# A change to a kernel

A Trainium2 kernel in raw Bass. Each change is traced through the code before it is run; then its result is given, and at the end why.

## The inputs

From the reference program:

~~~python
kernel_name = 'mk_prb_d1_jaxref_r4_10e0ce'
~~~

The reference program's inputs, by name, type and shape:

~~~text
L0_attn_x: float32 [2, 2048, 256]
L0_attn_W_in: float32 [256, 1024]
L0_attn_conv_w: float32 [512, 4]
L0_attn_conv_b: float32 [512]
L0_attn_W_x: float32 [512, 96]
L0_attn_W_dt: float32 [64, 512]
L0_attn_b_dt: float32 [512]
L0_attn_A_log: float32 [512, 16]
L0_attn_D: float32 [512]
L0_attn_W_out: float32 [512, 256]
L0_ffn_ln1_g: float32 [256]
L0_ffn_ln1_b: float32 [256]
L0_ffn_ln2_g: float32 [256]
L0_ffn_ln2_b: float32 [256]
L0_ffn_wq: float32 [256, 256]
L0_ffn_bq: float32 [256]
L0_ffn_wk: float32 [256, 256]
L0_ffn_bk: float32 [256]
L0_ffn_wv: float32 [256, 256]
L0_ffn_bv: float32 [256]
L0_ffn_wo: float32 [256, 256]
L0_ffn_bo: float32 [256]
L0_ffn_gate_w: float32 [256, 8]
L0_ffn_gate_b: float32 [8]
L0_ffn_w1: float32 [8, 256, 1024]
L0_ffn_b1: float32 [8, 1024]
L0_ffn_w2: float32 [8, 1024, 256]
L0_ffn_b2: float32 [8, 256]
~~~

## The kernel

This version passes the check below. Parts that the changes do not touch are left out, as marked.

~~~python
from contextlib import ExitStack
import concourse.bass as bass
from concourse import mybir
ALU = mybir.AluOpType
ACT = mybir.ActivationFunctionType
AX = mybir.AxisListType
F32 = mybir.dt.float32
BF16 = mybir.dt.bfloat16
I32 = mybir.dt.int32
ds = bass.ds
P = 128
BANK = 512
EPS = 1e-5
HEADS = 16
HD = 16
GH = 4
VW = HD + 1
STACK = 6 * HD
Q_PARTS = [0, 0, 1, 0, 2, 1]
K_PARTS = [0, 1, 0, 2, 0, 1]
MT = 256
class Place:
    def __init__(self, nc, ctx, phase):
        self.nc, self.ctx, self.phase = nc, ctx, phase
    def sb(self, name, shape, dt=F32):
        return self.ctx.enter_context(self.nc.sbuf_tensor(f"{self.phase}_{name}", shape, dt))
    def ps(self, name, shape, dt=F32):
        return self.ctx.enter_context(self.nc.psum_tensor(f"{self.phase}_{name}", shape, dt))
    def sem(self, name):
        return self.ctx.enter_context(self.nc.semaphore(f"{self.phase}_{name}"))
class Chain:
    def __init__(self, eng, sem):
        self.eng, self.sem, self.base, self.n = eng, sem, 0, 0
    def at(self, base):
        self.base, self.n = base, 0
    def step(self, ins):
        self.n += 1
        ins.then_inc(self.sem, 1)
        self.eng.wait_ge(self.sem, self.base + self.n)
# ... lines 40 to 46 left out
def make_identity(pool, ident, sem):
    pool.memset(ident[:, :], 0.0).then_inc(sem, 1)
    pool.wait_ge(sem, 1)
    pool.affine_select(out=ident[:, :], in_=ident[:, :], compare_op=ALU.not_equal, fill=1.0,
                       base=0, pattern=[[-1, P]], channel_multiplier=1).then_inc(sem, 1)
def rstd_steps(dve, chain, var, root, r, tmp, var_ready, root_ready, n):
    dve.wait_ge(root_ready, n)
    dve.wait_ge(var_ready, n)
    chain.step(dve.reciprocal(r, root))
    chain.step(dve.tensor_tensor(tmp, r, r, ALU.mult))
    chain.step(dve.tensor_tensor(tmp, tmp, var, ALU.mult))
    chain.step(dve.tensor_scalar(tmp, tmp, -0.5, 1.5, ALU.mult, ALU.add))
    chain.step(dve.tensor_tensor(r, r, tmp, ALU.mult))
def phase_project(nc, x, g1, b1, wq, bq, wk, bk, wv, bv, xn_d, xnT_d, parts_d, v_d, batches):
    T, C = x.shape
    KC = C // P
    TG = BANK // P
    NB = T // batches // BANK
    GB = HEADS // GH
    assert NB % 2 == 0
    with ExitStack() as ctx:
        m = Place(nc, ctx, "proj")
        X = [m.sb(f"x{s}", [P, TG, C]) for s in range(2)]
        HN = [m.sb(f"hn{s}", [P, TG, C]) for s in range(2)]
        ST = m.sb("stats", [P, TG, 6])
        MV = m.sb("meanvar", [P, TG, 2])
        V, ROOT, R, TMP = (m.sb(n, [P, TG]) for n in ("var", "root", "rstd", "tmp"))
# ... lines 74 to 76 left out
        WQK = m.sb("wqk", [P, 2, KC, C])
# ... lines 78 to 80 left out
        ONE = m.sb("one", [1, P])
        ident = m.sb("ident", [P, P])
# ... lines 83 to 85 left out
        VS = [m.sb(f"vs{n}", [P, HEADS, VW]) for n in range(2)]
        pT = [m.ps(f"pT{n}", [P, BANK]) for n in range(4)]
        pQ = [m.ps(f"pQ{n}", [P, BANK]) for n in range(2)]
        pV = [m.ps(f"pV{n}", [P, BANK]) for n in range(2)]
        w_in = m.sem("w_in")
        id_ready = m.sem("id_ready")
# ... lines 92 to 127 left out
        with nc.Block() as block:
            @block.gpsimd
            def _(pool):
                make_identity(pool, ident, id_ready)
                def load_x(c, s):
                    pool.dma_start(X[s][:, :, :], x[ds(c * BANK, BANK), :].rearrange("(t p) c -> p t c", p=P)
# ... lines 134 to 147 left out
                def body(c, u, s, b, cb, left):
                    if left >= 1:
                        scale(c + 1, 1 - s)
                    if left >= 2:
# ... lines 152 to 156 left out
            def _(sp):
# ... lines 158 to 165 left out
                def store_xn(c, u, s):
                    sp.wait_ge(xn_done, c * TG + TG)
                    sp.dma_start(xn_d[ds(c * BANK, BANK), :].rearrange("(t p) c -> p t c", p=P),
                                 X[s][:, :, :]).then_inc(xn_out[s], 16)
                store_xn(0, 0, 0)
                def body(c, u, s, b, cb, left):
                    sp.wait_ge(turned_sb[0], c * KC + 2 * KC)
                    sp.sem_inc(waited_sp, 1)
                    sp.dma_start(xnT_d[:, ds(c * BANK, BANK)].rearrange("(k p) t -> p k t", p=P),
                                 TR[s][0][:, :, :]).then_inc(xnT_out[s], 16)
                    if left >= 1:
                        store_xn(c + 1, u + s, 1 - s)
                    for r in range(4):
                        qk, k = divmod(r, KC)
                        sp.wait_ge(qk_low, c * 4 + (r + 1))
                        sp.sem_inc(waited_sp, 1)
# ... lines 182 to 184 left out
                    for t in range(TG):
                        sp.wait_ge(v_sb, c * TG + (t + 3))
                        sp.dma_start(v_d[ds(b * GB, GB), ds(cb * BANK + t * P, P), :]
                                     .rearrange("g t x -> t g x"), VS[t % 2][:, :, :]
# ... lines 189 to 197 left out
            def _(pe):
                for s in range(2):
                    pe.sem_inc(rows_used[s], 1)
                pe.wait_ge(w_in, 16 * 8)
                pe.wait_ge(id_ready, 2)
                pe.wait_ge(ones_ready, 3)
                def body(c, u, s, b, cb, left):
                    for n in range(2):
# ... lines 206 to 209 left out
                        for k in range(KC):
                            pe.wait_ge(turned_sb[n], c * KC + (k + 1))
                            for t in range(TG):
                                mm = pe.transpose(pT[2 * n + k][:, t * P:(t + 1) * P],
                                                  (X, HN)[n][s][:, t, k * P:(k + 1) * P], ident[:, :])
                            mm.then_inc(turned[n], 1)
                    pe.wait_ge(turned_sb[1], c * KC + 2 * KC)
                    pe.sem_inc(rows_used[s], 1)
                    for r in range(4):
                        qk, k = divmod(r, KC)
                        pe.wait_ge(qk_hi, c * 4 + (r + 1))
                        for kk in range(KC):
                            mm = pe.matmul(pQ[r % 2][:, :], WQK[:, qk, kk, k * P:(k + 1) * P],
                                           TR[s][1][:, kk, :], start=(kk == 0), stop=(kk == KC - 1))
                        mm.then_inc(qk_ps, 1)
# ... lines 225 to 233 left out
            def _(act):
                act.sem_inc(turned_sb[0], KC)
                act.sem_inc(qk_hi, 2)
                act.sem_inc(v_sb, 2)
                for s in range(2):
                    act.sem_inc(xnT_out[s], 16)
                    act.sem_inc(parts_out[s], 16)
                    act.sem_inc(v_out[s], 16)
# ... lines 242 to 248 left out
                def body(c, u, s, b, cb, left):
                    act.wait_ge(xnT_out[s], u * 16 + 16)
                    for k in range(KC):
                        act.wait_ge(turned[0], c * KC + (k + 1))
                        act.copy(TR[s][0][:, k, :], pT[k][:, :]).then_inc(turned_sb[0], 1)
                    for r in range(4):
                        qk, k = divmod(r, KC)
                        if r % 2 == 0 and left >= 1:
                            root(c + 1, r // 2)
                        act.wait_ge(qk_ps, c * 4 + (r + 1))
                        act.wait_ge(qk_r, c * 4 + (r + 1))
                        act.activation(QF[r % 2][:, :], pQ[r % 2][:, :], ACT.Identity,
                                       bias=BQK[:, qk, k:k + 1]).then_inc(qk_f, 1)
                        act.wait_ge(parts_out[r % 2], c * 32 + (16 * (r // 2) + 16))
                        act.activation(QP[r % 2][:, 0, :], pQ[r % 2][:, :], ACT.Identity,
                                       bias=BQK[:, qk, k:k + 1]).then_inc(qk_hi, 1)
                    for t in range(TG):
                        act.wait_ge(v_ps, c * TG + (t + 1))
                        act.wait_ge(v_out[t % 2], c * 32 + (16 * (t // 2) + 16))
                        act.copy(VS[t % 2][:, :, 0:HD],
                                 pV[t % 2][:, 0:C].rearrange("p (h d) -> p h d", d=HD)).then_inc(v_sb, 1)
                chunks(act, body)
            @block.vector
            def _(dve):
                dve.sem_inc(turned_sb[1], KC)
                dve.sem_inc(qk_r, 2)
                dve.memset(ONE[:, :], 1.0).then_inc(ones_ready, 1)
                for n in range(2):
                    dve.memset(VS[n][:, :, HD:VW], 1.0).then_inc(ones_ready, 1)
                chain = Chain(dve, norm_s)
                def variance(c, s, n):
                    for t in range(TG):
                        chain.mark(dve.bn_stats(ST[:, t, :], X[s][:, t, :]))
                    chain.join()
                    dve.sem_inc(waited_v, 1)
                    for t in range(TG):
                        chain.mark(dve.bn_aggr(MV[:, t, :], ST[:, t, :]))
                    chain.join()
                    dve.tensor_scalar(V[:, :], MV[:, :, 1], EPS, None, ALU.add).then_inc(var_ready, 1)
                def normalise(c, s, n):
                    rstd_steps(dve, chain, V[:, :], ROOT[:, :], R[:, :], TMP[:, :],
                               var_ready, root_ready, c * 2 + (n + 1))
                    for t in range(TG):
                        ins = dve.tensor_scalar((X, HN)[n][s][:, t, :], X[s][:, t, :], MV[:, t, 0:1],
                                                R[:, t:t + 1], ALU.subtract, ALU.mult)
                        if n == 0:
                            ins.then_inc(xn_done, 1)
                    if n == 1:
                        ins.then_inc(hn_raw, 1)
                def norm(c, u, s, part):
                    if part == 0:
                        dve.wait_ge(x_in[s], u * 16 + 16)
                        variance(c, s, 0)
                    if part == 1:
                        normalise(c, s, 0)
                        dve.wait_ge(xn_done, c * TG + TG)
                        variance(c, s, 1)
                    if part == 2:
                        dve.wait_ge(rows_used[s], u + 1)
                        normalise(c, s, 1)
                for part in range(3):
                    norm(0, 0, 0, part)
                PER = chain.n
                def body(c, u, s, b, cb, left):
                    chain.at(c * PER + PER)
                    if left >= 1:
                        norm(c + 1, u + s, 1 - s, 0)
                    for k in range(KC):
                        dve.wait_ge(turned[1], c * KC + (k + 1))
                        dve.tensor_copy(TR[s][1][:, k, :], pT[2 + k][:, :]).then_inc(turned_sb[1], 1)
                    for r in range(4):
                        n = r % 2
                        if n == 0 and left >= 1:
                            norm(c + 1, u + s, 1 - s, r // 2 + 1)
                        dve.wait_ge(qk_f, c * 4 + (r + 1))
                        dve.wait_ge(qk_hi, c * 4 + (r + 3))
                        dve.tensor_tensor(QR[n][:, :], QF[n][:, :], QP[n][:, 0, :], ALU.subtract
                                          ).then_inc(qk_r, 1)
                        dve.wait_ge(qk_r, c * 4 + (r + 3))
                        dve.tensor_copy(QP[n][:, 1, :], QR[n][:, :]).then_inc(qk_mid, 1)
                        dve.wait_ge(qk_mid, c * 4 + (r + 1))
                        dve.tensor_tensor(QP[n][:, 2, :], QR[n][:, :], QP[n][:, 1, :], ALU.subtract
                                          ).then_inc(qk_low, 1)
                chunks(dve, body)
def phase_attention(nc, parts_d, v_d, oraw_d, slots_d, batches):
    L = parts_d.shape[3]
    QC = L // BANK
    KT = L // P
    QT = BANK // P
    GC = GH * HD
# ... lines 339 to 344 stand in the diff
    LOADS = 13
    SLOTS, ZR = slots_d.shape[0], 16 * P
    assert RING % QC == 0 and NI % RING == 0 and SM_KT * KT == NSM
    with ExitStack() as ctx:
        m = Place(nc, ctx, "attn")
        KS = [m.sb(f"ks{s}", [P, GH, L], BF16) for s in range(RING)]
        QS = [m.sb(f"qs{s}", [P, GH, BANK], BF16) for s in range(RING)]
        VS = [m.sb(f"vs{s}", [P, KT, GH, VW]) for s in range(RING)]
        PR = [m.sb(f"pr{n}", [P, 2, BANK]) for n in range(4)]
        OE = [m.sb(f"oe{n}", [P, BANK]) for n in range(2)]
# ... lines 355 to 388 stand in the diff
            return i * (RING // QC) + s // QC, s % QC, s, i
        def bodies(eng, body):
            if NI > RING:
                with eng.Fori(0, NI // RING - 1) as i:
                    for s in range(RING):
                        body(i, s, 9)
            for s in range(RING):
                body(NI // RING - 1, s, RING - 1 - s)
        with nc.Block() as block:
            @block.sync
            def _(sp):
                def load(i, s):
                    g, qc, slot, _ = where(i, s)
                    for a in range(6):
                        rows = slice(a * HD, (a + 1) * HD)
                        sp.dma_start(QS[slot][rows, :, :],
                                     parts_d[0, Q_PARTS[a]][ds(g * GC, GC), qc * BANK:(qc + 1) * BANK]
                                     .rearrange("(h c) t -> c h t", c=HD)).then_inc(ops_in[slot], 16)
                        sp.dma_start(KS[slot][rows, :, :],
                                     parts_d[1, K_PARTS[a]][ds(g * GC, GC), :]
                                     .rearrange("(h c) t -> c h t", c=HD)).then_inc(ops_in[slot], 16)
                    sp.dma_start(VS[slot][:, :, :, :],
                                 v_d[ds(g, 1), :, :].rearrange("g (k p) x -> p (g k) x", p=P)
# ... lines 412 to 422 stand in the diff
                    load(0, s)
                max_rows(0, 0)
                sp.wait_ge(zeroed, 1)
                for r in range(0, SLOTS, ZR):
                    k = min(ZR, SLOTS - r) // P
                    sp.dma_start(slots_d[r:r + k * P, :].rearrange("(t p) c -> p t c", p=P),
                                 ZERO[:, :].unsqueeze(1).to_broadcast([P, k, slots_d.shape[1]])
                                 ).then_inc(slots_out, 16)
                def body(i, s, left):
                    if left >= 3:
                        sp.wait_ge(pv_done, i * (RING * KT) + (s * KT + 2))
                        load(i, s + 3)
                    if left >= 1:
                        max_rows(i, s + 1)
                    sp.wait_ge(o_sb, i * RING + (s + 3))
                    sp.dma_start(oraw_d[ds(i * RING + s, 1), :, :].rearrange("i p q -> p (i q)"),
                                 OE[s % 2][:, :]).then_inc(o_out[s % 2], 16)
                bodies(sp, body)
                sp.wait_ge(slots_out, 16 * -(-SLOTS // ZR))
                for n in range(2):
# ... lines 443 to 450 stand in the diff
            @block.tensor
            def _(pe):
                def scores_max(i, s, n0, n1):
                    _, _, slot, use = where(i, s)
                    for n in range(n0, n1):
                        head, rest = divmod(n, QT * QC)
# ... lines 457 to 474 stand in the diff
                        mm = pe.matmul(pS[pair][:, h, :],
                                       KS[slot][0:STACK_M, 2 * pair + h, kt * P:(kt + 1) * P],
                                       QS[slot][0:STACK_M, 2 * pair + h, :], start=True, stop=True)
# ... lines 478 to 493 stand in the diff
                scores(0, 0, 0, 1)
                def body(i, s, left):
                    for kt in range(KT):
                        n = kt * SM_KT
                        ahead = [(i, s, kt + 1)] if kt + 1 < KT else [(i, s + 1, 0)] if left >= 1 else []
                        for pair in range(2):
                            if ahead:
                                scores(*ahead[0], pair)
                            if left >= 2:
                                scores_max(i, s + 2, n + pair * SM_KT // 4, n + (pair + 1) * SM_KT // 4)
# ... lines 504 to 511 stand in the diff
                def copy_out(i, s):
# ... lines 513 to 519 stand in the diff
                    for kt in range(KT):
                        act.wait_ge(pv_done, i * (RING * KT) + (s * KT + kt + 1))
                        for pair in range(2):
                            act.wait_ge(s_ps, i * (RING * 2 * KT) + (s * 2 * KT + kt * 2 + pair + 1))
                            act.activation(PR[2 * (kt % 2) + pair][:, :, :], pS[pair][:, :, :], ACT.Exp,
                                           scale=HD ** -0.5).then_inc(p_sb, 1)
                        if kt == 0:
                            copy_out(i, s)
                bodies(act, body)
                copy_out(NI // RING - 1, RING)
# ... lines 530 to 550 stand in the diff
                    chain.step(dve.tensor_tensor(MR[:, :], MN[:, :], MS[:, 0, :], ALU.subtract))
# ... lines 552 to 559 stand in the diff
                maxima(0, 1, 0, NSM)
# ... lines 561 to 572 stand in the diff
    DI = w_out.shape[0]
    N = a_log.shape[1] // (DI // P)
    R = w_dt.shape[0]
    KC, JT = C // P, DI // P
    NCH = T // BANK
    CB = NCH // batches
    QN = 4
    NQ = N // QN
    TG = BANK // P
    TAPS = conv_w.shape[1] // JT
    NPS = 2 * JT + 1 + JT
    assert NCH % 2 == 0 and CB % 2 == 0 and NQ == 4 and JT == 4
    with ExitStack() as ctx:
        m = Place(nc, ctx, "mamba")
        WIN = m.sb("win", [P, KC, 2 * DI])
        WX = m.sb("wx", [P, JT, R + 2 * N])
        WDT = m.sb("wdt", [R, DI])
        WOUT = m.sb("wout", [P, JT, C])
        CW = m.sb("cw", [P, JT, TAPS])
        CBI = m.sb("cb", [P, JT])
        BDT = m.sb("bdt", [P, JT])
        AN = m.sb("an", [P, JT, N])
        DS = m.sb("ds", [P, JT])
        MK = m.sb("mk", [P, NCH])
        ident = m.sb("ident", [P, P])
        HS = m.sb("hs", [P, JT, N])
        CR = m.sb("cr", [P, JT, TAPS - 1])
        XT = [m.sb(f"xt{s}", [P, KC, BANK]) for s in range(2)]
        XC = m.sb("xc", [P, JT, BANK + TAPS - 1])
        XV = m.sb("xv", [P, JT, BANK])
        XS = [m.sb(f"xs{s}", [P, JT, BANK]) for s in range(2)]
        GT = [m.sb(f"gt{s}", [P, JT, BANK]) for s in range(2)]
        DT = [m.sb(f"dt{s}", [P, JT, BANK]) for s in range(2)]
        U = [m.sb(f"u{s}", [P, JT, BANK]) for s in range(2)]
        DR = m.sb("dr", [R + 2 * N, BANK])
        BQ = [m.sb(f"bq{n}", [P, 2, QN, BANK]) for n in range(2)]
        DA = [m.sb(f"da{n}", [P, QN, BANK]) for n in range(2)]
        DB = [m.sb(f"db{n}", [P, QN, BANK]) for n in range(2)]
        H = [m.sb(f"h{n}", [P, QN, BANK]) for n in range(2)]
        Z = m.sb("z", [P, JT, BANK])
        MO = m.sb("mo", [P, TG, C])
        E = XC[:, :, TAPS - 1:TAPS - 1 + BANK]
        pY = [m.ps(f"pY{j}", [P, BANK]) for j in range(JT)]
        pP = [m.ps(f"pP{n}", [P, BANK]) for n in range(2)]
        pW = [m.ps(f"pW{n}", [P, BANK]) for n in range(2)]
        w_ld = m.sem("w_ld")
        id_ready = m.sem("id_ready")
        ready = m.sem("ready")
        a_ready = m.sem("a_ready")
        xt_in = [m.sem(f"xt_in{s}") for s in range(2)]
        p_ps = m.sem("p_ps")
        p_sb = m.sem("p_sb")
        steps_s = m.sem("steps")
        conv_done = m.sem("conv_done")
        cr_kept = m.sem("cr_kept")
        xc_free = m.sem("xc_free")
        xs_done = m.sem("xs_done")
        bc_out = m.sem("bc_out")
        bc_there = m.sem("bc_there")
        b_in = [m.sem(f"b_in{n}") for n in range(2)]
        c_in = [m.sem(f"c_in{n}") for n in range(2)]
        e_done = m.sem("e_done")
        dt_part = m.sem("dt_part")
        dt_done = m.sem("dt_done")
        u_done = m.sem("u_done")
        da_done = m.sem("da_done")
        db_done = m.sem("db_done")
        scanned = m.sem("scanned")
        hs_kept = m.sem("hs_kept")
        hc_done = m.sem("hc_done")
        y_done = m.sem("y_done")
        z_raw = m.sem("z_raw")
        z_done = m.sem("z_done")
        w_ps = m.sem("w_ps")
        w_sb = m.sem("w_sb")
        mo_out = m.sem("mo_out")
        UNITS = NQ * JT
        def bodies(eng, body):
            body(0, 0, 0, True, NCH == 1, NCH > 2)
            looped = max(0, (NCH - 3) // 2)
# ... lines 653 to 658 left out
        with nc.Block() as block:
            @block.sync
            def _(sp):
# ... lines 662 to 673 left out
                def load_rows(c, q, n, done):
                    rows = bc_d[ds(c, 1), n * N + q * QN:n * N + (q + 1) * QN, :]
                    sp.dma_start(BQ[q % 2][:, n, :, :],
                                 rows.rearrange("c n t -> c (n t)").to_broadcast([P, QN * BANK])
                                 ).then_inc(done[q % 2], 16)
                def load_b(c, q):
                    if q == 0:
                        sp.wait_ge(bc_out, c * 16 + 16)
                        sp.sem_inc(bc_there, 1)
# ... lines 683 to 722 left out
            def _(pool):
                pool.sem_inc(db_done, 8)
                make_identity(pool, ident, id_ready)
# ... lines 726 to 743 left out
                def body(c, u, s, first, last, more):
                    for k in range(UNITS):
                        q, j = divmod(k, JT)
# ... lines 747 to 760 left out
            def _(act):
                act.wait_ge(w_ld, 16 * 9)
                act.activation(AN[:, :, :], AN[:, :, :], ACT.Exp).then_inc(a_ready, 1)
                def bank(s, n):
                    return pP[(s + n) % 2]
                def conv_in(c, s, tiles=range(JT)):
                    act.wait_ge(xc_free, c + 1)
                    for j in tiles:
                        act.wait_ge(p_ps, c * NPS + (j + 1))
                        act.copy(XC[:, j, TAPS - 1:], bank(s, j)[:, :])
                        act.activation(XV[:, j, :], bank(s, j)[:, :], ACT.Identity,
# ... lines 772 to 776 left out
                def gate_out(c, s, tiles=range(JT)):
                    for j in tiles:
                        n = 2 * JT + 1 + j
                        act.wait_ge(p_ps, c * NPS + (n + 1))
                        act.activation(GT[s][:, j, :], bank(s, n)[:, :], ACT.Silu).then_inc(p_sb, 1)
                def low_rank(c, s, first=False):
# ... lines 783 to 785 left out
                    act.copy(DR[:, :], bank(s, JT)[0:R + 2 * N, :]).then_inc(p_sb, 1)
                def dt_raw(c, s, tiles=range(JT)):
                    for j in tiles:
                        n = JT + 1 + j
                        act.wait_ge(p_ps, c * NPS + (n + 1))
                        act.activation(XV[:, j, :], bank(s, n)[:, :], ACT.Identity, bias=BDT[:, j:j + 1]
# ... lines 792 to 802 left out
                def decay(c, s, k):
                    q, j = divmod(k, JT)
# ... lines 805 to 809 left out
                def mo_copy(c):
                    act.wait_ge(mo_out, c * 16 + 16)
                    for n in range(2):
                        act.wait_ge(w_ps, c * 2 + (n + 3))
                        act.copy(MO[:, 2 * n:2 * n + 2, :], pW[n][:, :]).then_inc(w_sb, 1)
                act.sem_inc(p_sb, 2)
                act.sem_inc(w_sb, 2)
                act.sem_inc(mo_out, 16)
# ... lines 818 to 852 left out
            def _(pe):
                def into(c, s, n, pairs, rows=P):
                    pe.wait_ge(p_sb, c * NPS + (n + 1))
                    for i, (w, x) in enumerate(pairs):
                        mm = pe.matmul(pP[(s + n) % 2][0:rows, :], w, x, start=(i == 0),
                                       stop=(i == len(pairs) - 1))
                    mm.then_inc(p_ps, 1)
                def project_in(c, u, s, half, tiles=range(JT)):
                    pe.wait_ge(xt_in[s], u * 16 + 16)
                    for j in tiles:
                        w = slice((half * JT + j) * P, (half * JT + j + 1) * P)
                        into(c, s, half * (2 * JT + 1) + j, [(WIN[:, k, w], XT[s][:, k, :]) for k in range(KC)])
# ... lines 865 to 871 left out
                def project_out(c):
                    pe.wait_ge(z_done, c * JT + JT)
                    for n in range(2):
                        pe.wait_ge(w_sb, c * 2 + (n + 1))
                        for t in range(2):
                            for j in range(JT):
                                mm = pe.matmul(pW[n][:, t * C:(t + 1) * C],
                                               Z[:, j, (2 * n + t) * P:(2 * n + t + 1) * P],
                                               WOUT[:, j, :], start=(j == 0), stop=(j == JT - 1))
                        mm.then_inc(w_ps, 1)
                pe.sem_inc(y_done, 2)
                pe.sem_inc(w_ps, 2)
                pe.wait_ge(w_ld, 16 * 9)
                pe.wait_ge(id_ready, 2)
# ... lines 886 to 889 left out
                def body(c, u, s, first, last, more):
                    if not last:
                        project_in(c + 1, u + s, 1 - s, 0, (0, 1))
                    for k in range(UNITS):
                        q, j = divmod(k, JT)
# ... lines 895 to 897 left out
                        for n in range(QN):
                            mm = pe.matmul(pY[j][:, :], ident[:, :], H[k % 2][:, n, :],
                                           start=(q == 0 and n == 0), stop=(q == NQ - 1 and n == QN - 1))
                        mm.then_inc(y_done, 1)
# ... lines 902 to 920 left out
            def _(dve):
                def conv(c, s, chain):
                    dve.wait_ge(p_sb, c * NPS + (JT + 2))
                    chain.step(dve.tensor_scalar(XC[:, :, 0:TAPS - 1], CR[:, :, :], MK[:, ds(c, 1)],
                                                 None, ALU.mult))
                    for k in range(TAPS - 1):
                        for j in range(JT):
                            ins = dve.scalar_tensor_tensor(out=XV[:, j, :], in0=XC[:, j, k:k + BANK],
# ... lines 929 to 932 left out
                        if k < TAPS - 2:
                            chain.step(ins)
# ... lines 935 to 952 left out
                dve.sem_inc(xc_free, 1)
                dve.sem_inc(scanned, 2)
                dve.sem_inc(hc_done, 8)
                dve.sem_inc(z_raw, JT)
                chain.step(dve.memset(MK[:, :], 1.0))
                for b in range(batches):
                    chain.step(dve.memset(MK[:, b * CB:b * CB + 1], 0.0))
                chain.step(dve.memset(HS[:, :, :], 0.0))
                chain.step(dve.memset(CR[:, :, :], 0.0))
# ... lines 962 to 969 left out
                def body(c, u, s, first, last, more):
# ... lines 971 to 974 left out
                    for k in range(UNITS):
                        q, j = divmod(k, JT)
# ... lines 977 to 1004 left out
def phase_route(nc, x, xn_d, mo_d, oraw_d, wo, bo, g2, b2, gate_w, gate_b, slots_d, BASE, SLOT, TE, batches):
    T, C = x.shape
    NT, KC, TG = T // P, C // P, BANK // P
# ... lines 1008 to 1010 left out
    GB = HEADS // GH
    QC = NB
    RING = min(4, NB)
    assert NB % RING == 0
    with ExitStack() as ctx:
# ... lines 1016 to 1019 left out
        GBI = m.sb("gb", [1, NE])
        G = m.sb("g", [P, C])
        B = m.sb("b", [P, C])
        ONE = m.sb("one", [1, P])
        ident = m.sb("ident", [P, P])
# ... lines 1025 to 1031 left out
        HN = m.sb("hn", [P, NT, C])
# ... lines 1033 to 1046 left out
        pA = [m.ps(f"pA{n}", [P, C]) for n in range(TG)]
        pT = [m.ps(f"pT{n}", [P, 2, KC, P]) for n in range(2)]
        pG = m.ps("pG", [P, NT, NE])
        pCN = m.ps("pCN", [P, 2, NT, NE])
        w_in = m.sem("w_in")
        id_ready = m.sem("id_ready")
# ... lines 1053 to 1062 left out
        chain_s = m.sem("chain")
# ... lines 1064 to 1076 left out
        def use(b, cb):
            return b * NB + cb, b * (NB // RING) + cb // RING
        def chunks(eng, body):
            def batch(b, last):
                for cb in range(NB):
                    c, u = use(b, cb)
# ... lines 1083 to 1087 left out
        with nc.Block() as block:
            @block.sync
            def _(sp):
# ... lines 1091 to 1096 left out
                def body(b, cb, c, u, s, last):
                    sp.wait_ge(base_s, c * 2 + 2)
                    for k in range(KC):
                        for g in range(2):
                            raw = oraw_d[ds(b * (GB * QC) + (2 * k + g) * QC + cb, 1), :, :] \
                                .rearrange("i (h r) q -> h (i r) q", r=P // GH)
                            half = slice(g * GH * HD, (g + 1) * GH * HD)
                            sp.dma_start(OT[s][half, k, :], raw[:, 0:HD, :]).then_inc(o_in[s], 16)
                            sp.dma_start(SM[s][half, k, :],
                                         raw[:, HD:VW, :].to_broadcast([GH, HD, BANK])).then_inc(o_in[s], 16)
                    rows = ds(c * BANK, BANK)
                    sp.dma_start(XN[s][:, :, :], xn_d[rows, :].rearrange("(t p) c -> p t c", p=P)
                                 ).then_inc(o_in[s], 16)
                    for n, src in enumerate((x, mo_d)):
                        sp.dma_start(XR[s][:, n, :, :], src[rows, :].rearrange("(t p) c -> p t c", p=P)
# ... lines 1112 to 1114 left out
            def _(pool):
                make_identity(pool, ident, id_ready)
# ... lines 1117 to 1123 left out
                pool.sem_inc(base_s, 2 * RING)
                def body(b, cb, c, u, s, last):
# ... lines 1126 to 1137 left out
                    pool.sem_inc(waited_p, 1)
# ... lines 1139 to 1147 left out
            def _(pe):
                pe.wait_ge(w_in, 16 * 6)
                pe.wait_ge(id_ready, 2)
# ... lines 1151 to 1161 left out
                def gate(n):
                    pe.wait_ge(t_sb, n + 1)
                    for h in range(2):
# ... lines 1165 to 1168 left out
                        mm = pe.matmul(pG[:, t, :], ONE[:, :], GBI[:, :], start=False, stop=True)
                    mm.then_inc(g_ps, 1)
                for n in range(NT // 2):
# ... lines 1172 to 1174 left out
                    for h in range(2):
                        for k in range(KC):
                            mm = pe.transpose(pT[n % 2][:, h, k, :], HN[:, 2 * n + h, k * P:(k + 1) * P],
                                              ident[:, :])
                    mm.then_inc(t_ps, 1)
# ... lines 1180 to 1186 left out
            def _(act):
# ... lines 1188 to 1190 left out
                for n in range(NT // 2):
# ... lines 1192 to 1194 left out
                    act.copy(HT[n % 2][:, :, :, :], pT[n % 2][:, :, :, :]).then_inc(t_sb, 1)
            @block.vector
            def _(dve):
# ... lines 1198 to 1201 left out
                dve.sem_inc(x1_read, TG)
# ... lines 1203 to 1212 left out
                def body(b, cb, c, u, s, last):
                    if not last:
                        scale(*use(b, cb + 1), (cb + 1) % RING)
                    norm.at(c * PER)
                    for t in range(TG):
# ... lines 1218 to 1222 left out
                        dve.sem_inc(waited_v, 1)
                        dve.bn_stats(ST[:, t:t + 1, :], row).then_inc(x1_read, 1)
                    dve.wait_ge(x1_read, c * TG + 2 * TG)
                    dve.sem_inc(waited_v, 1)
# ... lines 1227 to 1244 left out
                chain.step(dve.tensor_copy(LG[:, :, :], pG[:, :, :]))
                chain.step(dve.tensor_reduce(MXL[:, :], LG[:, :, :], AX.X, ALU.max))
                chain.step(dve.tensor_tensor(EQ[:, :, :], LG[:, :, :], over_e(MXL[:, :]), ALU.is_equal))
                chain.step(dve.tensor_tensor(EQ[:, :, :], EQ[:, :, :], over_t(WT[:, :]), ALU.mult))
                chain.step(dve.tensor_reduce(MW[:, :], EQ[:, :, :], AX.X, ALU.max))
                chain.step(dve.tensor_copy(EQ[:, :, :], over_t(WT[:, :])))
# ... lines 1251 to 1254 left out
                chain.step(dve.tensor_copy(TOT[:, :, :], pCN[:, 1, :, :]))
# ... lines 1256 to 1258 left out
                chain.step(ins)
                chain.step(dve.tensor_tensor(POS[:, :, :], INC[:, :, :], TOT[:, :, :], ALU.subtract))
                chain.step(dve.tensor_tensor(POS[:, :, :], POS[:, :, :], pCN[:, 0, :, :], ALU.add))
                chain.step(dve.tensor_scalar(CNT[:, :], INC[:, NT - 1, :], float(MT - 1), None, ALU.add))
                chain.step(dve.tensor_copy(CNTI[:, :], CNT[:, :]))
                chain.step(dve.tensor_scalar(CNTI[:, :], CNTI[:, :], MT.bit_length() - 1, None,
                                             ALU.logical_shift_right))
                chain.step(dve.tensor_copy(NBF[:, :], CNTI[:, :]))
                chain.step(dve.tensor_tensor_scan(BEND[:, :], UNIT[:, 0:NE], NBF[:, :], 0.0, ALU.mult, ALU.add))
                chain.step(dve.tensor_tensor(BST[:, :], BEND[:, :], NBF[:, :], ALU.subtract))
                chain.step(dve.scalar_tensor_tensor(out=POS[:, :, :], in0=over_t(BST[:, :]), scalar=float(MT),
                                                    in1=POS[:, :, :], op0=ALU.mult, op1=ALU.add))
                chain.step(dve.tensor_tensor(POS[:, :, :], POS[:, :, :], OH[:, :, :], ALU.mult))
                chain.step(dve.tensor_reduce(MW[:, :], POS[:, :, :], AX.X, ALU.add))
                dve.tensor_copy(SLOT[:, :], MW[:, :]).then_inc(slot_done, 1)
                shape = [P, NTL, NE]
                chain.step(dve.tensor_tensor(CMP[:, :, :], JT[:, :].unsqueeze(2).to_broadcast(shape),
                                             BEND[:, :].unsqueeze(1).to_broadcast(shape), ALU.is_ge))
                chain.step(dve.tensor_reduce(TEF[:, :], CMP[:, :, :], AX.X, ALU.add))
                chain.step(dve.tensor_scalar(TEF[:, :], TEF[:, :], float(NE - 1), None, ALU.min))
                chain.step(dve.tensor_copy(TE[:, :], TEF[:, :]))
def phase_experts(nc, w1, b1, w2, b2, slots_d, ys_d, TE):
    E, C, F = w1.shape
    NTL = TE.shape[1]
    KC, KF, TT = C // P, F // P, MT // P
    with ExitStack() as ctx:
# ... lines 1285 to 1290 left out
        XT = [m.sb(f"xt{s}", [P, KC, MT]) for s in range(2)]
        HM = [m.sb(f"hm{s}", [P, KF, MT]) for s in range(2)]
        YO = [m.sb(f"yo{s}", [P, TT, C]) for s in range(2)]
        ONE = m.sb("one", [1, P])
        ident = m.sb("ident", [P, P])
        pT = [m.ps(f"pT{n}", [P, KC, MT]) for n in range(2)]
        pH = [m.ps(f"pH{n}", [P, 2, MT]) for n in range(KF // 2)]
        pY = [m.ps(f"pY{n}", [P, TT, C]) for n in range(2)]
        id_ready = m.sem("id_ready")
# ... lines 1300 to 1319 left out
        with nc.Block() as block:
            @block.sync
            def _(sp):
                def load(j, s):
                    e = sp.value_load(TE[0:1, ds(j, 1)], min_val=0, max_val=E - 1)
                    sp.dma_start(XR[s][:, :, :],
                                 slots_d[ds(j * MT, MT), :].rearrange("(t p) c -> p t c", p=P)
# ... lines 1327 to 1334 left out
                for s in range(2):
                    sp.sem_inc(y_out[s], 16)
                load(0, 0)
                def body(j, u, s, last):
# ... lines 1339 to 1344 left out
                    sp.dma_start(ys_d[ds(j * MT, MT), :].rearrange("(t p) c -> p t c", p=P),
# ... lines 1346 to 1350 left out
            def _(pool):
                make_identity(pool, ident, id_ready)
            @block.tensor
            def _(pe):
                def turn(j, u, s):
                    pe.wait_ge(x_in[s], u * 16 + 16)
                    pe.wait_ge(x_sb, j + 1)
                    for k in range(KC):
                        for t in range(TT):
                            mm = pe.transpose(pT[s][:, k, t * P:(t + 1) * P],
                                              XR[s][:, t, k * P:(k + 1) * P], ident[:, :])
                    mm.then_inc(x_ps, 1)
                pe.sem_inc(y_ps, 2)
                pe.wait_ge(id_ready, 2)
                pe.wait_ge(one_ready, 1)
                turn(0, 0, 0)
                def body(j, u, s, last):
                    pe.wait_ge(x_sb, j + 3)
                    pe.wait_ge(w1_in[s], u * 32 + 32)
                    for n in range(NH):
                        pe.wait_ge((h_act, h_dve)[n % 2], j * (NH // 2) + (n // 2 + 1))
                        for f in range(2 * n, 2 * n + 2):
                            for k in range(KC):
                                mm = pe.matmul(pH[n][:, f % 2, :], W1[s][:, k, f * P:(f + 1) * P],
                                               XT[s][:, k, :], start=(k == 0), stop=(k == KC - 1))
                        mm.then_inc(h_ps, 1)
# ... lines 1377 to 1380 left out
                    for t in range(TT):
# ... lines 1382 to 1387 left out
                        mm = pe.matmul(pY[s][:, t, :], ONE[:, :], B2[s][:, :], start=False, stop=True)
                    mm.then_inc(y_ps, 1)
                bodies(pe, body)
            @block.scalar
            def _(act):
                act.sem_inc(h_act, NH // 2)
                act.sem_inc(y_sb, 2)
                def body(j, u, s, last):
# ... lines 1396 to 1404 left out
                    act.copy(YO[s][:, :, :], pY[s][:, :, :]).then_inc(y_sb, 1)
                bodies(act, body)
            @block.vector
            def _(dve):
                dve.memset(ONE[:, :], 1.0).then_inc(one_ready, 1)
                dve.sem_inc(x_sb, 2)
                dve.sem_inc(h_dve, NH // 2)
# ... lines 1412 to 1427 left out
def phase_output(nc, ys_d, out, BASE, SLOT):
    T, C = out.shape
    NT, TG = T // P, BANK // P
    with ExitStack() as ctx:
# ... lines 1432 to 1436 left out
        with nc.Block() as block:
# ... lines 1438 to 1444 left out
            def _(dve):
                for g in range(NT // TG):
                    rows = slice(g * TG, (g + 1) * TG)
                    dve.wait_ge(got[g], 16 * TG)
                    dve.tensor_tensor(Y[:, rows, :], Y[:, rows, :], BASE[:, rows, :], ALU.add).then_inc(added, 1)
# ... lines 1450 to 1456 left out
def build(nc, a, out, batches):
    x = a["x"]
    T, C = x.shape
# ... lines 1460 to 1463 left out
    NTL = T // MT + E - 1
# ... lines 1465 to 1469 left out
    v_d = scratch("v_d", [batches * HEADS // GH, L, GH * VW])
    bc_d = scratch("bc_d", [NCH, N2, BANK])
    mo_d = scratch("mo_d", [T, C])
    oraw_d = scratch("oraw_d", [batches * HEADS // GH * (L // BANK), P, BANK])
    slots_d = scratch("slots_d", [NTL * MT, C])
    ys_d = scratch("ys_d", [NTL * MT, C])
# ... lines 1476 to 1480 left out
    with ExitStack() as ctx:
        m = Place(nc, ctx, "kept")
        BASE = m.sb("base", [P, T // P, C])
        SLOT = m.sb("slot", [P, T // P], I32)
# ... lines 1485 to 1521 left out
~~~

## The check

Each version is built for the chip and then run in the instruction-level simulator with its race detector on. The run must end, and the outputs must be finite and agree with the reference within bounds. A version can fail by a data race, a semaphore race, a deadlock, NaN or inf, wrong values, a read of memory that it has not written, or a refusal by the build. The simulator fills memory that was never written with NaN and refuses most reads of bytes that still belong to an earlier tile.

## Change 1, to the kernel above

~~~diff
--- before.py
+++ after.py
@@ -339,6 +339,7 @@
     NG = batches * HEADS // GH
     NI = NG * QC
     RING = 4
+    NX = 3
     NSM = GH * QT * QC
     SM_KT = NSM // KT
     STACK_M = STACK + 3
@@ -355,34 +356,34 @@
         MX = m.sb("mx", [P, NSM])
         MN = m.sb("mn", [P, GH * QT])
         MR = m.sb("mr", [P, GH * QT])
-        MS = m.sb("ms", [P, P // (GH * QT), GH * QT], BF16)
-        MB = [m.sb(f"mb{n}", [P, P], BF16) for n in range(2)]
+        MS = m.sb("ms", [P, 4, GH * QT], BF16)
+        MT = [m.sb(f"mt{n}", [P, 2, 32], BF16) for n in range(2)]
         ZERO = m.sb("zero", [P, slots_d.shape[1]])
-        ident = m.sb("ident", [P, P])
-        identb = m.sb("identb", [P, P], BF16)
         pS = [m.ps(f"pS{n}", [P, 2, BANK]) for n in range(2)]
-        pX = [m.ps(f"pX{n}", [P, BANK]) for n in range(2)]
-        pO = [m.ps(f"pO{n}", [P, BANK]) for n in range(2)]
+        pX = [m.ps(f"pX{n}", [P, BANK]) for n in range(NX)]
+        pO = m.ps("pO", [P, BANK])
         ops_in = [m.sem(f"ops_in{s}") for s in range(RING)]
         mrow_in = [m.sem(f"mrow_in{s}") for s in range(RING)]
-        id_ready = m.sem("id_ready")
         ones_ready = m.sem("ones_ready")
-        rest_zero = m.sem("rest_zero")
         zeroed = m.sem("zeroed")
         slots_out = m.sem("slots_out")
         x_ps = m.sem("x_ps")
         x_max = m.sem("x_max")
         mchain_s = m.sem("mchain")
         m_split = m.sem("m_split")
-        m_ps = m.sem("m_ps")
-        m_sb = m.sem("m_sb")
+        m_turned = m.sem("m_turned")
         s_ps = m.sem("s_ps")
         p_sb = m.sem("p_sb")
         pv_done = m.sem("pv_done")
         o_sb = m.sem("o_sb")
         o_out = [m.sem(f"o_out{n}") for n in range(2)]
-        def turned_max(s):
-            return pO[s % 2].bitcast(BF16)[:, 0:P]
+        def bank(s, n):
+            return (s % RING + n) % NX
+        def freed(s, n):
+            if n >= NX:
+                return n - NX + 1
+            before = [k - NSM for k in range(NSM) if bank(s - 1, k) == bank(s, n)]
+            return max(before) + 1
         def where(i, s):
             i = i + s // RING if s >= RING else i
             s = s % RING
@@ -412,11 +413,15 @@
                                  ).then_inc(ops_in[slot], 16)
                 def max_rows(i, s):
                     _, _, slot, _ = where(i, s)
-                    sp.wait_ge(m_sb, i * RING + (s + 1))
+                    sp.wait_ge(m_turned, i * RING + (s + 1))
                     for a in range(3):
-                        sp.dma_start(QS[slot][STACK + a:STACK + a + 1, :, :],
-                                     MB[s % 2][a * GH * QT:(a + 1) * GH * QT, :]
-                                     ).then_inc(mrow_in[slot], 16)
+                        half, j = divmod(a * GH * QT, 32)
+                        rows = QS[slot][STACK + a:STACK + a + 1, :, :].rearrange(
+                            "o h (t g i) -> o (h t) g i", g=P // 32, i=32)
+                        for g in range(P // 32):
+                            sp.dma_start(rows[:, :, g, :],
+                                         MT[s % 2][g * 32 + j:g * 32 + j + GH * QT, half, :]
+                                         ).then_inc(mrow_in[slot], 16)
                 for n in range(2):
                     sp.sem_inc(o_out[n], 32)
                 for s in range(3):
@@ -443,8 +448,6 @@
                     sp.wait_ge(o_out[n], 16 * (NI // 2 + 2))
             @block.gpsimd
             def _(pool):
-                make_identity(pool, ident, id_ready)
-                pool.wait_ge(id_ready, 2)
                 for s in range(RING):
                     pool.memset(KS[s][STACK:STACK_M, :, :], 1.0).then_inc(ones_ready, 1)
                     pool.wait_ge(ones_ready, s + 1)
@@ -457,18 +460,15 @@
                         qt, part = divmod(rest, QC)
                         if n == 0:
                             pe.wait_ge(ops_in[slot], use * (16 * LOADS) + 16 * LOADS)
-                        pe.wait_ge(x_max, i * (RING * NSM) + (s * NSM + n + 1))
-                        pe.matmul(pX[n % 2][:, :], QS[slot][0:STACK, head, qt * P:(qt + 1) * P],
+                        if s > 0 or n >= NX:
+                            pe.wait_ge(x_max, i * (RING * NSM) + (s * NSM + freed(s, n)))
+                        pe.matmul(pX[bank(s, n)][:, :], QS[slot][0:STACK, head, qt * P:(qt + 1) * P],
                                   KS[slot][0:STACK, head, part * BANK:(part + 1) * BANK],
                                   start=True, stop=True).then_inc(x_ps, 1)
-                def max_turn(i, s):
-                    pe.wait_ge(o_sb, i * RING + (s + 1))
-                    pe.wait_ge(m_split, i * RING + (s + 1))
-                    pe.transpose(turned_max(s), MS[:, :, :], identb[:, :]).then_inc(m_ps, 1)
                 def scores(i, s, kt, pair):
                     _, _, slot, use = where(i, s)
                     if kt == 0 and pair == 0:
-                        pe.wait_ge(mrow_in[slot], use * 48 + 48)
+                        pe.wait_ge(mrow_in[slot], use * 192 + 384)
                     z = s * 2 * KT + kt * 2 + pair
                     pe.wait_ge(p_sb, i * (RING * 2 * KT) + (z + 1))
                     for h in range(2):
@@ -478,16 +478,15 @@
                     mm.then_inc(s_ps, 1)
                 def values(i, s, kt):
                     pe.wait_ge(p_sb, i * (RING * 2 * KT) + (s * 2 * KT + kt * 2 + 4))
+                    if kt == 0:
+                        pe.wait_ge(o_sb, i * RING + (s + 1))
                     for h in range(GH):
-                        mm = pe.matmul(pO[s % 2][32 * h:32 * h + VW, :], VS[s][:, kt, h, :],
+                        mm = pe.matmul(pO[32 * h:32 * h + VW, :], VS[s][:, kt, h, :],
                                        PR[2 * (kt % 2) + h // 2][:, h % 2, :],
                                        start=(kt == 0), stop=(kt == KT - 1))
                     mm.then_inc(pv_done, 1)
                 pe.sem_inc(pv_done, 2)
-                pe.wait_ge(id_ready, 3)
                 scores_max(0, 0, 0, NSM)
-                pe.wait_ge(rest_zero, 1)
-                max_turn(0, 0)
                 scores_max(0, 1, 0, NSM)
                 pe.wait_ge(ones_ready, RING)
                 scores(0, 0, 0, 0)
@@ -504,8 +503,6 @@
                         values(i, s, kt)
                         if left >= 2:
                             scores_max(i, s + 2, n + SM_KT // 2, n + SM_KT)
-                        if kt == 2 and left >= 1:
-                            max_turn(i, s + 1)
                 bodies(pe, body)
             @block.scalar
             def _(act):
@@ -513,7 +510,7 @@
                     n = (s - 1) % 2
                     act.wait_ge(o_out[n], i * (16 * RING // 2) + (16 * ((s - 1) // 2) + 32))
                     act.wait_ge(pv_done, i * (RING * KT) + (s * KT + 2))
-                    act.copy(OE[n][:, :], pO[n][:, :]).then_inc(o_sb, 1)
+                    act.copy(OE[n][:, :], pO[:, :]).then_inc(o_sb, 1)
                 act.sem_inc(p_sb, 2)
                 act.wait_ge(o_sb, 1)
                 def body(i, s, left):
@@ -530,21 +527,19 @@
             @block.vector
             def _(dve):
                 chain = Chain(dve, mchain_s)
-                chain.step(dve.memset(pO[0][:, :], 0.0))
-                dve.memset(pO[1][:, :], 0.0).then_inc(o_sb, 1)
-                dve.wait_ge(id_ready, 2)
-                dve.tensor_copy(identb[:, :], ident[:, :]).then_inc(id_ready, 1)
-                dve.memset(MS[:, 3:, :], 0.0).then_inc(rest_zero, 1)
+                dve.memset(pO[:, :], 0.0).then_inc(o_sb, 1)
+                chain.step(dve.memset(MS[:, 3, :], 0.0))
                 dve.memset(ZERO[:, :], 0.0).then_inc(zeroed, 1)
-                dve.sem_inc(x_max, 2)
+                for slot in range(RING):
+                    dve.sem_inc(mrow_in[slot], 192)
                 def maxima(i, s, n0, n1):
                     for n in range(n0, n1):
                         dve.wait_ge(x_ps, i * (RING * NSM) + (s * NSM + n + 1))
-                        dve.tensor_reduce(MX[:, n:n + 1], pX[n % 2][:, :], AX.X, ALU.max
+                        dve.tensor_reduce(MX[:, n:n + 1], pX[bank(s, n)][:, :], AX.X, ALU.max
                                           ).then_inc(x_max, 1)
                 def split(i, s):
                     chain.at(i * (RING * 4) + (s * 4 + 1))
-                    dve.wait_ge(x_max, i * (RING * NSM) + ((s + 1) * NSM + 2))
+                    dve.wait_ge(x_max, i * (RING * NSM) + (s + 1) * NSM)
                     chain.step(dve.tensor_reduce(MN[:, :], MX[:, :].rearrange("p (x a) -> p x a", a=QC),
                                                  AX.X, ALU.max, negate=True))
                     chain.step(dve.tensor_copy(MS[:, 0, :], MN[:, :]))
@@ -552,8 +547,10 @@
                     chain.step(dve.tensor_copy(MS[:, 1, :], MR[:, :]))
                     dve.tensor_tensor(MS[:, 2, :], MR[:, :], MS[:, 1, :], ALU.subtract).then_inc(m_split, 1)
                 def turned(i, s):
-                    dve.wait_ge(m_ps, i * RING + (s + 1))
-                    dve.tensor_copy(MB[s % 2][:, :], turned_max(s)).then_inc(m_sb, 1)
+                    dve.wait_ge(m_split, i * RING + (s + 1))
+                    if s > 0:
+                        dve.wait_ge(mrow_in[(s + 2) % RING], i * 192 + (384 if s >= 2 else 192))
+                    dve.transpose(MT[s % 2][:, :, :], MS[:, :, :]).then_inc(m_turned, 1)
                 maxima(0, 0, 0, NSM)
                 split(0, 0)
                 turned(0, 0)
@@ -561,12 +558,9 @@
                 def body(i, s, left):
                     if left >= 1:
                         split(i, s + 1)
-                    if left >= 2:
-                        maxima(i, s + 2, 0, 3 * SM_KT)
-                    if left >= 1:
                         turned(i, s + 1)
                     if left >= 2:
-                        maxima(i, s + 2, 3 * SM_KT, NSM)
+                        maxima(i, s + 2, 0, NSM)
                 bodies(dve, body)
 def phase_mamba(nc, xnT_d, w_in, conv_w, conv_b, w_x, w_dt, b_dt, a_log, d_skip, w_out, bc_d, mo_d, batches):
     C, T = xnT_d.shape
~~~

### Trace

1. The diff, hunk by hunk.
   - Constants: `NX = 3`.
   - Allocation: `MS` becomes [128, 4, 16]; `MT` (two of [128, 2, 32] BF16) replaces `MB`; `ident` and `identb` go. `pX` becomes three banks and `pO` one. `id_ready`, `rest_zero`, `m_ps`, `m_sb` go and `m_turned` comes. `bank` and `freed` are new.
   - `max_rows`: 12 small DMAs instead of 3, waiting on `m_turned`.
   - Pool: the identity is removed.
   - PE: `scores_max` waits on `freed(s, n)`; `max_turn` is removed; `scores` waits `use * 192 + 384`; `values` gains an `o_sb` wait at `kt == 0` and writes the single `pO`.
   - ACT: `copy_out` reads the single `pO`.
   - DVE: setup memsets, `mrow_in` preset of 192, `maxima` on `bank`, `split` wait without +2, `turned` as a 32×32 transpose, and one `maxima` call per body.

2. Names and PSUM. Does the local `MT` hide the module constant 256? Every printed use of `MT` in `phase_attention` is the new list, and `ZR` uses `16 * P`, so nothing reads it unbound. Banks: `pS` 2×2, `pX` 3, `pO` 1, total 8, the whole PSUM.

3. Layout of the turned maxima. With GH*QT = 16, `divmod(a * 16, 32)` gives (0,0), (0,16), (1,0). A 32×32 block transpose puts MS[g*32+i, column half*32+j] at MT[g*32+j, half, i]; the Trainium skill describes the VectorE transpose as independent 32×32 blocks. The source rows g*32+j to +16 are 16 by 32 and the destination `rows[:, :, g, :]` is 1 by 16 by 32, with time t*128+g*32+i. Equal counts, right addresses. The fourth MS row is zeroed before any split. The output view [128,2,32] against input [128,4,16] has 64 columns on both sides; the skill does not say whether the differing view shapes matter to the builder.

4. `pX` ring. For s=0 the bank is n%3, and n=3 waits `x_max` ≥ 1, n=15 waits ≥ 13, each the reader of three before. For s=1 with NSM=16, `bank(1,0)=1`; the last k with k%3=1 is 13, so freed is -2 and the wait is 16-2=14, which is reader 13 done. With NSM=32, `bank(1,0)=1` and k=31 matches, so the wait is 32: slower but still met, because DVE runs `maxima` without needing the next matmul. For s=4, `s % RING` gives 0 and s-1=3, the bank actually used. This closes. Removing `dve.sem_inc(x_max, 2)` agrees with `(s + 1) * NSM` in `split`.

5. `mrow_in`. Preset 192 plus 12×16=192 gives 384 for use 0, matching `use * 192 + 384`. `turned(i, 1)` waits slot 3 ≥ i*192+192: at i=0 the preset, at i=1 384, which is the completed use 0. `turned(i, 2)` waits slot 0 ≥ i*192+384 and `turned(i, 4)` waits slot 2 at the same value; these are the readers of `MT[s % 2]` two instances back. The next 12 DMAs into a slot start only after a later `m_turned`, so no other increment can meet these waits. The full count is required each time, as the skill demands of DMA semaphores.

6. DVE chain. The setup leaves `mchain` at 1 through the `MS[:, 3, :]` memset, and `split` takes four steps from i*16+s*4+1. `m_split` is i*4+s+1 at the transpose. Rewriting MS in the next `split` follows a full `x_max` wait whose reduces are queued behind the transpose on a queue the skill calls strict FIFO. Closed.

7. `pO`. Is the one bank free when `values(i, s, 0)` starts? The `o_sb` count: `dve.memset(pO[:, :], 0.0).then_inc(o_sb, 1)` gives 1. `copy_out(i, s)` is called at `kt == 0` of every body, including s=0, and copies the output of instance s-1. So `copy_out(0,0)` (the zeros) brings 2, `copy_out(0,1)`, which takes instance 0, brings 3, and `copy_out(0,2)` brings 4. SP agrees: `sp.wait_ge(o_sb, i * RING + (s + 3))` is 3 for instance 0.

8. The PE wait is `pe.wait_ge(o_sb, i * RING + (s + 1))`. At s=0 it is 1, the memset alone; at s=1 it is 2, which is `copy_out(0,0)`; at s=2 it is 3, `copy_out(0,1)`. Instance 1's first matmul needs `copy_out(0,1)`, count 3, and asks for 2. This was the number of the removed `max_turn`, where the two-bank `pO[s % 2]` had been drained one instance earlier. With one bank it is one copy short. At s=3 it asks 4 and needs 5.

9. Does another wait cover it? `values` also waits `p_sb` ≥ i*8KT... precisely i*(RING*2*KT)+s*2*KT+4 at kt=0. With the preset 2 this is the two exponentials of kt=0. On ACT the order is exponential pair 0, exponential pair 1, then `if kt == 0: copy_out(i, s)`. The copy is therefore issued after the increments that release PE. `scores(i, s, 1, pair)` waits `p_sb` up to the same count, and `scores_max` waits on `x_max`, which DVE gives. The ACT side waits `pv_done` ≥ i*RING*KT+s*KT+2; with the preset 2 that is all of instance s-1, so it orders the copy after the previous writes but not before the next. `o_out` comes from DMA. No printed path leads from the copy's completion to the first `values` matmul.

10. Step 9's count for p_sb is restated plainly: i*(RING*2*KT) + s*2*KT + 4; the first notation there is void. The conclusion stands: the ACT read of all 128 partitions of `pO` and PE writes to 32h..32h+16 in the same bank and quadrants are unordered. The skill states such a PE write against a ScalarE read on one bank and quadrant is a collision with no arbitration.

11. Deadlock elsewhere? `values(0,0,0)` needs only the memset, and `copy_out(i, s)` needs instance s-1, already issued. SP's `max_rows(i, s+1)` follows a store that needs `copy_out` of a running body. No cycle appears.

12. Weighing: the layout and counters of the new transpose route hold; the shape of the transpose operands remains a small build risk. The `pO` conflict exists in every instance, already at (0,0) between the zero copy and the first PV matmul, and is unordered on any schedule. Stale or overwritten values could follow, but the race detector should meet the unordered pair first. The forecast is a data race on the `pO` bank.

Verdict before the run: it fails with a data race (chance of passing: 5 in 100).

### Result

The version failed with a data race.

~~~text
PsumBankConflict: PSUM bank conflict (core 0): PE WRITE(attn_pO) and the earlier Activation READ(attn_pO) both use PSUM bank 7, partitions 0-31, and nothing orders them: the earlier instruction is Activation instruction #868 and engine PE is only synchronized with Activation instructions through #867.
Prior Instruction I-9959 : ACT TensorCopy wait:S[attn_pv_done]>=R[Activation_tmp_9956] out=[dt.float32@attn_oe1_set:[[512, 128], [1, 512]]] in=[dt.float32@attn_pO_set:[[512, 128], [1, 512]]]  update:S[attn_o_sb]++1
Current Instruction I-6967 :  PE Matmult wait:S[attn_o_sb]>=R[PE_tmp_6964] out=[dt.float32@attn_pO_set:[[512, 17], [1, 512]]] in=[dt.float32@attn_pr0_set:[[1024, 128], [1, 512]], dt.float32@attn_vs0_set:[[1088, 128], [1, 17]]] start_tensor_calc=True stop_tensor_calc=False tile_size=(128, 32) tile_position=(0, 0) 
~~~

## Trying a fix

Step 8 found this fault: `values` waits `o_sb` at `i * RING + (s + 1)`, one copy short. Activation #868 in the message is the `copy_out` read of `attn_pO` in bank 7, while PE is ordered only through #867. The repair makes PE wait for count `i * RING + s + 2`.

~~~diff
--- before.py
+++ after.py
@@ -480,5 +480,5 @@
                     pe.wait_ge(p_sb, i * (RING * 2 * KT) + (s * 2 * KT + kt * 2 + 4))
                     if kt == 0:
-                        pe.wait_ge(o_sb, i * RING + (s + 1))
+                        pe.wait_ge(o_sb, i * RING + (s + 2))
                     for h in range(GH):
                         mm = pe.matmul(pO[32 * h:32 * h + VW, :], VS[s][:, kt, h, :],
~~~

The memset gives `o_sb` 1 and `copy_out(i, s)` brings it to `i * RING + s + 2`, so the first `values` matmul now follows the copy. That copy needs only the scores and values already issued and a store two outputs back, so no cycle is seen. The remaining risk is a second fault in the `mrow_in` counts or the `pX` ring, which the early stop may have hidden; both recount correctly. Chance of passing: 88 in 100.

The patched version passed the check.

The pass bears out the forecast for `o_sb`: with `s + 2` the copy is ordered before the first matmul into `pO`, which cures the fault. The `mrow_in` counts and the `pX` ring held in the same run; the patched version was not run on a chip. It gives up the overlap of the copy with `values` at `kt == 0`, which one `pO` bank cannot allow. Issuing `copy_out` ahead of the exponentials of `kt == 0` is another place, not tried.

## Why change 1 failed

The rule is that a PSUM bank and quadrant may not be read by one engine and written by another without an order between them. The Trainium skill's PSUM page says that such an overlap raises `PSUM_COLLISION` and spoils the read. In the passing kernel `max_turn(i, s + 1)` waited in body s for `copy_out(i, s)`, which protected the alternating `pO` banks. Where the two overlap in time, a chip should raise that error.

The trace in hindsight. Steps 7 to 9 decided it.

Step 11, "`values(0,0,0)` needs only the memset", is false: before the patch it also waited `p_sb` ≥ 4, the preset 2 plus two exponentials. Step 10, "the first notation there is void", is false: with RING = 4, i*8KT equals i*(RING*2*KT).

Step 3's doubt over the transpose's differing view shapes is settled for the build and the simulator, since the patched version keeps that line. The `pX` ring, the 192 and 384 counts and the `mchain` base also pass there unchanged. Step 4's NSM of 16 and 32 were assumed sizes.

To carry over. When two PSUM banks are merged into one, recount each wait that guarded reuse: the matmul must now wait for the copy that reads the immediately preceding contents, not the one before it.
